# A change to a kernel

A Trainium2 kernel in raw Bass. Each change is traced through the code before it is run; then its result is given, and at the end why.

## The inputs

From the reference program:

~~~python
kernel_name = 'mk_prb_d1_jaxref_r8_1df775'
_drawn_inputs = setup_inputs
def setup_inputs(seed: int=0):
    np.random.seed(seed)
    _w = jnp.asarray
    def _L0_attn_setup():
        import jax, jax.numpy as jnp
        import numpy as np
        B, T, D, H = (4, 256, 128, 16)
        HD = D // H
        EPS = 1e-05
        NEG = 10000000000.0
        key = jax.random.key(seed)
        k1, k2, k3 = jax.random.split(key, 3)
        return {'target': jax.random.normal(k1, (B, T, D), dtype=jnp.float32), 'w_qkv': jax.random.normal(k2, (D, 3 * D), dtype=jnp.float32) * 0.02, 'w_proj': jax.random.normal(k3, (D, D), dtype=jnp.float32) * (0.02 / np.sqrt(24.0)), 'b_proj': jnp.zeros((D,), dtype=jnp.float32), 'ln_gamma': jnp.ones((D,), dtype=jnp.float32), 'ln_beta': jnp.zeros((D,), dtype=jnp.float32)}
    _L0_attn_in = _L0_attn_setup()
    def _L0_ffn_setup():
        import jax, jax.numpy as jnp
        import numpy as np
        E, D, MULT, K = (8, 128, 4, 2)
        B, S = (4, 256)
        H = MULT * D
        key = jax.random.key(seed)
        k0, k1, k2, k3 = jax.random.split(key, 4)
        x = jax.random.normal(k0, (B, S, D), dtype=jnp.float32)
        Wr = jax.random.normal(k1, (E, D), dtype=jnp.float32) * D ** (-0.5)
        W1 = jax.random.normal(k2, (E, D, H), dtype=jnp.float32) * D ** (-0.5)
        b1 = jnp.zeros((E, H), dtype=jnp.float32)
        W2 = jax.random.normal(k3, (E, H, D), dtype=jnp.float32) * H ** (-0.5)
        b2 = jnp.zeros((E, D), dtype=jnp.float32)
        return {'x': x, 'Wr': Wr, 'W1': W1, 'b1': b1, 'W2': W2, 'b2': b2}
    _L0_ffn_in = _L0_ffn_setup()
    _d = {'L0_attn_target': _L0_attn_in['target'], 'L0_attn_w_qkv': _L0_attn_in['w_qkv'], 'L0_attn_w_proj': _L0_attn_in['w_proj'], 'L0_attn_b_proj': _L0_attn_in['b_proj'], 'L0_attn_ln_gamma': _L0_attn_in['ln_gamma'], 'L0_attn_ln_beta': _L0_attn_in['ln_beta'], 'L0_ffn_Wr': _L0_ffn_in['Wr'], 'L0_ffn_W1': _L0_ffn_in['W1'], 'L0_ffn_b1': _L0_ffn_in['b1'], 'L0_ffn_W2': _L0_ffn_in['W2'], 'L0_ffn_b2': _L0_ffn_in['b2']}
    _x0 = _d['L0_attn_target']
    _d['L0_attn_target'] = jax.random.normal(jax.random.fold_in(jax.random.key(seed), 1), (32, 256, 128), dtype=_x0.dtype)
    del _x0
    return _d
def setup_inputs(seed=0):
    import zlib
    import numpy as np
    out = dict(_drawn_inputs(seed))
    spreads = {'L0_attn_b_proj': (0.0, 0.1),
     'L0_attn_ln_gamma': (1.0, 0.2),
     'L0_attn_ln_beta': (0.0, 0.1),
     'L0_ffn_b1': (0.0, 0.544),
     'L0_ffn_b2': (0.0, 0.371)}
    factors = {'L0_attn_w_qkv': 8.0, 'L0_attn_w_proj': 8.0}
    for name, (base, spread) in spreads.items():
        noise = np.random.default_rng([zlib.crc32(name.encode()), seed]).standard_normal(out[name].shape)
        drawn = base * np.exp(spread * noise) if base else spread * noise
        out[name] = jnp.asarray(drawn.astype(out[name].dtype))
    for name, factor in factors.items():
        out[name] = (out[name] * factor).astype(out[name].dtype)
    return out
~~~

## The kernel

This version passes the check below. Parts that the changes do not touch are left out, as marked.

~~~python
from contextlib import ExitStack
import concourse.bass as bass
from concourse import mybir
F32 = mybir.dt.float32
F16 = mybir.dt.float16
BF16 = mybir.dt.bfloat16
I32 = mybir.dt.int32
U32 = mybir.dt.uint32
ALU = mybir.AluOpType
ACT = mybir.ActivationFunctionType
AX = mybir.AxisListType
P = 128
def attention_and_moe(nc, x, w_qkv, w_proj, b_proj, gamma, beta, w_router, w1, b1, w2, b2, out):
    B, T, D = x.shape
    E, _, HID = w1.shape
    H = 16
    HD = D // H
    QT = T // P
    NT = B * QT
    HC = HID // P
    G, J = 4, 4
    ROWS = P // J
    SHIFT_ROW = 3
    LN_EPS = 1e-5
# ... lines 25 to 27 left out
    S = 2 * P
    NS = B * T * 2 // S + E
    SW = D + 5
    NOWHERE = float(1 << 29)
    CHUNKS = 4
    TC = NT // CHUNKS
    assert D == P and QT == 2 and HD == 8 and G * J == H and ROWS == 4 * HD
    ctx = ExitStack()
    with ctx:
        def sb(name, shape, dt=F32):
            return ctx.enter_context(nc.sbuf_tensor(name, shape, dt))
        def sem(name):
            return ctx.enter_context(nc.semaphore(name))
        qk_rows = nc.dram_tensor("qk_rows", [2, 2, P, 4, T], F16).ap()
        parts_dram = nc.dram_tensor("parts_dram", [2 * B * T + NS * S, D], F32).ap()
        x_slots = nc.dram_tensor("x_slots", [NS * S, SW], F32).ap()
# ... lines 44 to 57 stand in the diff
        beta_bc = sb("beta_bc", [P, D])
        head_edge = sb("head_edge", [P, H])
        is_edge = sb("is_edge", [P, 1])
        stats = sb("stats", [P, NT, 6])
        mean = sb("mean", [P, NT])
        var = sb("var", [P, NT])
# ... lines 64 to 72 stand in the diff
        v_aug = sb("v_aug", [P, 2, QT, H, 32])
        shift = sb("shift", [P, QT, J, G])
        shift_T = sb("shift_T", [H, T], F16)
# ... lines 76 to 81 left out
        x2 = sb("x2", [P, QT, D])
        st2 = sb("st2", [P, QT, 6])
        mv2 = sb("mv2", [P, QT, 2])
        rstd2 = sb("rstd2", [P, QT])
        y2 = sb("y2", [P, QT, D])
        PIECES = E
        piece = (pieces_f32[:, 0, :], pieces_f32[:, 1, :])
        others, place, rank, prob = (probs[:, u, 0:NT * E].rearrange("p (t e) -> p t e", e=E) for u in range(4))
        is_top16, key16 = (probs[:, 4, NT * E // 2 * u:NT * E // 2 * (u + 1)].bitcast(BF16).rearrange("p (t e) -> p t e", e=E) for u in range(2))
        pick16 = probs[:, 5, 0:NT * E].bitcast(BF16).rearrange("p (c t e) -> p c t e", c=2, e=E)
        top = sb("top", [P, 2, NT])
# ... lines 93 to 112 left out
        packed_i = sb("packed_i", [P, 2, RUNS], I32)
        slot = sb("slot", [P, 2, NT])
# ... lines 115 to 121 stand in the diff
        b2_twice = sb("b2_twice", [2, E, D])
        b2_high, b2_parts = (split[:, 4 * u:4 * u + 4, :].rearrange("p r q -> p (r q)").rearrange("p (e d) -> p e d", e=E)
# ... lines 124 to 137 left out
        wide = [ctx.enter_context(nc.psum_tensor(f"wide{i}", [P, 1024], F32)) for i in range(2)]
        logits = wide[0][:, 0:NT * E].rearrange("p (t e) -> p t e", e=E)
        bank = {n: ctx.enter_context(nc.psum_tensor(f"bank_{n}", [P, 512], F32)) for n in ("maxA", "maxB", "head", "misc")}
        x_loaded = [sem(f"x_loaded{c}") for c in range(2 * CHUNKS)]
        weights_loaded = sem("weights_loaded")
        consts = sem("consts")
        prep = sem("prep")
        var_ready = sem("var_ready")
        rstd_ready = sem("rstd_ready")
        moments_ready = sem("moments_ready")
# ... lines 148 to 160 stand in the diff
        qk_hi_ready = sem("qk_hi_ready")
        qk_high_ready = sem("qk_high_ready")
# ... lines 163 to 167 left out
        xpb_ready = sem("xpb_ready")
        st2_ready = sem("st2_ready")
# ... lines 170 to 175 stand in the diff
        fill_ready = sem("fill_ready")
        slots_filled = sem("slots_filled")
        less_top = sem("less_top")
        exp_router = sem("exp_router")
# ... lines 180 to 202 left out
        PROJECT, MAXIMA, SOFT, FINISH, LAST = range(5)
        SEND = SOFT
        STAGES = 5
        USES = [
# ... lines 207 to 209 left out
            ("maxB", "m5", MAXIMA), ("wide1", "s1", SOFT), ("misc", "oT0", FINISH),
            ("maxA", "m6", MAXIMA), ("maxB", "m7", MAXIMA), ("wide0", "s2", SOFT),
            ("misc", "oT1", FINISH), ("maxA", "m8", MAXIMA), ("maxB", "m9", MAXIMA),
            ("head", "onT", FINISH), ("wide1", "s3", SOFT), ("maxA", "m10", MAXIMA),
# ... lines 214 to 220 stand in the diff
        def has(s, stage):
            return 0 <= s - stage < B if isinstance(s, int) else True
        def use(s, what):
            name = next(n for n, w, _ in USES if w == what)
            mine = [(w, h) for n, w, h in USES if n == name]
# ... lines 226 to 237 left out
        def full(eng, s, what):
            name, before = use(s, what)
            eng.wait_ge(filled[name], before + 1)
            return buf(name), emptied[name]
# ... lines 242 to 244 left out
        def later(eng, sem_, count, when):
            if when:
                eng.wait_ge(sem_, count)
        def beyond(s, n):
            return s > n if isinstance(s, int) else True
        def steps(eng, step, after=((), ()), first_tile=None, written_out=False):
# ... lines 251 to 257 stand in the diff
            if count:
                with eng.Fori(0, count // 2) as i:
                    for k in range(2):
                        step(i * 2 + (first_whole + k), k)
            for s in range(first_whole + count, B + STAGES - 1):
                if s == B + 2 and first_tile:
                    experts = first_tile()
                step(s, s % 2)
            return experts
# ... lines 267 to 270 left out
        def tiles(eng, step, load=True, experts=None, begun=0):
# ... lines 272 to 288 left out
        def sends(s, what):
# ... lines 290 to 292 left out
            else:
                places = ("m0", "s1", "s3") if (s - TAIL) % 2 == 0 else SEND_AFTER
                begin = 2 * (TAIL - SEND) + (5 * (s - TAIL) + 1) // 2
            return [t for u, t in enumerate(range(begin, begin + len(places))) if places[u] == what and 0 <= t < NT]
        def part_of(i, low):
            w, at = 2 * (2 * i // PIECES) + low, 2 * HID * (i % (PIECES // 2))
            return w_parts[:, w, at:at + 2 * HID]
# ... lines 300 to 309 stand in the diff
            else:
                eng.wait_ge(normed_dve, g - ACT_GROUPS + 1)
        block = ctx.enter_context(nc.Block())
        @block.sync
        def _(sp):
            xt = x.rearrange("b (t p) d -> p (b t) d", p=P)
# ... lines 316 to 336 stand in the diff
                kr = qk_rows[par, 1, :, :, :].rearrange("(g jd) t q -> (jd t) g q", g=G)
                for j in range(J):
                    rows = slice(ROWS * j, ROWS * (j + 1))
                    sp.dma_start(q_diag[rows, par, gs, j, :], qr[j, :, gs, :]).then_inc(half_loaded[h], 16)
                sp.dma_start(k_cat[:, par, gs, :], kr[:, gs, :]).then_inc(half_loaded[h], 16)
            def step(s, par):
# ... lines 343 to 346 left out
                if has(s, MAXIMA):
                    b = s - MAXIMA
                    if has(s - 1, SOFT):
                        name, before = use(s - 1, "s5")
                        sp.wait_ge(filled[name], before + 1)
# ... lines 352 to 357 stand in the diff
                    sp.wait_ge(qk_high_ready, s + 1)
                    sp.nop(nofuse=True)
                    sp.dma_start(qk_rows[par, :, :, :, :].rearrange("c p t q -> p c (t q)"),
# ... lines 361 to 367 left out
                if has(s, MAXIMA):
                    b = s - MAXIMA
                    made(sp, s, "shift")
                    sp.nop(nofuse=True)
# ... lines 372 to 377 stand in the diff
            sp.wait_ge(packing, EXPERTS_PACKED)
            def tile(s, k, experts):
                quad = k % 4
                if not first(s):
                    return
                later(sp, xg_used, s * 2 - 6, beyond(s, 3))
                sp.nop(nofuse=True)
                sp.dma_start(xg[:, quad, :, :], x_slots[bass.ds(s * S, S), :].rearrange("(t p) d -> p t d", p=P)).then_inc(xg_loaded[quad], 16)
# ... lines 386 to 389 left out
            for c in range(LAST_CHUNKS):
                if c >= PART_BUFS:
                    sp.wait_ge(out_ready, c - PART_BUFS + 1)
                sp.dma_start(parts[:, c % PART_BUFS, :, :], both[:, LC * c:LC * (c + 1), :]).then_inc(parts_loaded[c % PART_BUFS], 16)
# ... lines 394 to 400 stand in the diff
            pool.memset(ident16[:, :], 0.0).then_inc(consts, 1)
            pool.memset(mask16[:, :], 0.0).then_inc(consts, 1)
            pool.memset(half[:, :], -0.5).then_inc(consts, 1)
            pool.memset(ones[:, :], 1.0).then_inc(consts, 1)
# ... lines 405 to 422 left out
            pool.iota(xn_rows[:, :, D + 1], pattern=[[2 * P, NT]], base=0, channel_multiplier=2,
                      allow_small_or_imprecise_dtypes=True).then_inc(consts, 1)
            pool.memset(xn_rows[:, :, D + 3], 1.0).then_inc(consts, 1)
            pool.iota(minus_row[:, :], pattern=[[0, 1]], base=0, channel_multiplier=-1,
# ... lines 427 to 448 stand in the diff
                                            in_=xn_rows[:, t, :], in_offset=None).then_inc(sent[t % 2], 16)
            def mask(s, u):
# ... lines 451 to 462 left out
            def step(s, par):
                if isinstance(s, int) and s == SEND:
                    pool.wait_ge(slots_filled, 256)
                    pool.wait_ge(route, ROUTE_DONE)
                for _, what, stage_ in USES:
                    if what[0] == "s" and what != "shift" and has(s, SOFT):
                        mask(s, int(what[1:]))
                    for t in sends(s, what):
# ... lines 471 to 481 stand in the diff
            def tile(s, k, experts):
                if second(s):
                    of = (k - 2) % DEST_BUFS
                    pool.wait_ge(y_ready, s * 2 - 2)
                    pool.nop(nofuse=True)
                    for t in range(2):
                        pool.indirect_dma_start(out=parts_dram, out_offset=bass.IndirectOffsetOnAxis(ap=dest[:, of, t:t + 1].bitcast(U32), axis=0),
                                                in_=y[:, of % Y_BUFS, t, :], in_offset=None).then_inc(placed[of], 16)
            tiles(pool, tile, load=False)
        @block.scalar
        def _(act):
            act.dma_start(wqkv[:, :], w_qkv).then_inc(weights_loaded, 16)
            act.dma_start(wp[:, :], w_proj).then_inc(weights_loaded, 16)
            act.dma_start(wr[:, :], w_router).then_inc(weights_loaded, 16)
# ... lines 496 to 530 stand in the diff
                        pass
                    elif what == "qk":
                        ps, _ = full(act, s, what)
# ... lines 534 to 539 left out
                    elif what in ("o0", "o1"):
                        ps, empty = full(act, s, what)
                        half_ = int(what[1:])
                        act.activation(o_T[:, 2 * half_:2 * half_ + 2, :], ps[:, :], ACT.Copy).then_inc(empty, 1)
                    elif what == "onT":
                        copy(s, what, o_nT[:, :], T)
                    elif what == "shift":
# ... lines 547 to 554 stand in the diff
            def hidden(s, par, e, half_):
                act.wait_ge(h_filled, s * 2 + (half_ + 1))
                for c in range(HC // 2 * half_, HC // 2 * (half_ + 1)):
                    act.activation(hT[:, par, c, :], wide[par][:, S * c:S * (c + 1)], ACT.Gelu,
                                   bias=b1_all[:, bass.ds(e, 1), c:c + 1].rearrange("p a b -> p (a b)")).then_inc(h_ready, 1)
# ... lines 560 to 563 left out
            def tile(s, k, experts):
# ... lines 565 to 574 left out
                if second(s):
# ... lines 576 to 580 left out
                    for t in range(2):
                        act.activation(y[:, of % Y_BUFS, t, :], bank[("head", "maxB")[par]][:, D * t:D * (t + 1)], ACT.Copy,
                                       scale=chosen[:, of, t, 0:1]).then_inc(y_ready, 1)
            def first_tile():
                act.wait_ge(expert_weights, 32)
                act.wait_ge(packing, EXPERTS_PACKED)
# ... lines 587 to 592 stand in the diff
                act.wait_ge(out_ready, c + 1)
                act.dma_start(out.rearrange("b (t p) d -> p (b t) d", p=P)[:, LC * c:LC * (c + 1), :],
                              x_all[:, LC * c:LC * (c + 1), :]).then_inc(out_stored, 16)
            act.wait_ge(out_stored, 16 * LAST_CHUNKS)
        @block.vector
        def _(dve):
            V = nc.vector
            dve.wait_ge(consts, 23)
            V.tensor_reduce(is_edge[:, :], head_edge[:, :], axis=AX.X, op=ALU.max).then_inc(prep, 1)
            dve.wait_ge(prep, 1)
            V.tensor_scalar(split[:, 7, :], split[:, 7, :], is_edge[:, :], SHIFT_UNIT, ALU.add, ALU.mult).then_inc(prep, 1)
            def normalise_group(g):
# ... lines 605 to 642 stand in the diff
                route_count += 1
                ins.then_inc(route, 1)
# ... lines 645 to 649 left out
            def picks():
                nonlocal route_count
                then(V.tensor_copy(order16[:, :], order[:, :]))
                dve.wait_ge(logits_filled, 1)
                for c in range(2):
                    of = (logits, others)[c]
                    then(V.tensor_reduce(top[:, c, :], of[:, :, :], axis=AX.X, op=ALU.max))
                    then(V.tensor_tensor(is_top16[:, :, :], of[:, :, :], over_experts(top[:, c, :]), ALU.is_equal))
                    then(V.tensor_tensor(key16[:, :, :], is_top16[:, :, :], over_tiles(order16[:, :], NT), ALU.mult))
                    then(V.tensor_reduce(best[:, c, :], key16[:, :, :], axis=AX.X, op=ALU.max))
                    then(V.tensor_tensor(pick16[:, c, :, :], over_tiles(order16[:, :], NT), over_experts(best[:, c, :]), ALU.is_equal))
                    if c == 0:
                        then(V.scalar_tensor_tensor(out=others[:, :, :].rearrange("p t e -> p (t e)"),
                                                    in0=pick16[:, 0, :, :].rearrange("p t e -> p (t e)"), scalar=-FAR,
                                                    in1=wide[0][:, 0:NT * E], op0=ALU.mult, op1=ALU.add))
                assert route_count == ROUTE_PICKED + 1, route_count
# ... lines 666 to 739 left out
            def low_parts(s):
                ps, empty = full(dve, s, "qk")
                dve.wait_ge(qk_hi_ready, s + 1)
                V.tensor_tensor(split[:, 2:6:3, :], ps[:, :].rearrange("p (c q) -> p c q", c=2),
                                split[:, 0:5:4, :], ALU.subtract).then_inc(empty, 1)
                V.tensor_copy(split[:, 1:7:5, :], split[:, 0:5:4, :]).then_inc(qk_high_ready, 1)
            def add_and_measure(s):
# ... lines 747 to 752 stand in the diff
                    V.bn_stats(st2[:, t, :], x2[:, t, :]).then_inc(st2_ready, 1)
                dve.wait_ge(st2_ready, b * 2 + 2)
                dve.nop(nofuse=True)
                for t in range(QT):
                    V.bn_aggr(mv2[:, t, :], st2[:, t, :]).then_inc(mv2_ready, 1)
                dve.wait_ge(mv2_ready, b * 3 + 2)
# ... lines 759 to 774 stand in the diff
                        pass
                    elif what[0] == "m":
                        maximum(s, int(what[1:]))
                    elif what == "qk":
                        low_parts(s)
                    elif what[:2] == "oT":
                        normalise(s, int(what[2:]))
                        if what == "oT1" and isinstance(s, int) and s == B + 1:
                            split_b2()
                    elif what == "proj":
                        for i in pieces(s - 1) if isinstance(s, int) else ():
                            low_piece(i)
                        add_and_measure(s)
                    if what == LAST_AFTER and has(s, LAST):
                        last(s)
                if isinstance(s, int) and s == FINISH:
                    pack_experts()
# ... lines 792 to 812 left out
            def tile(s, k, experts):
                quad = k % 4
                par = quad % 2
                if first(s):
                    dve.wait_ge(xg_loaded[quad], (s - quad) * 4 + 16)
                    V.scalar_tensor_tensor(out=chosen[:, k, :, :], in0=xg[:, quad, :, D + 4:D + 5].to_broadcast([P, 2, 2]),
                                           scalar=padded_experts[:, bass.ds(s + 2, 1)], in1=xg[:, quad, :, D + 2:D + 4],
                                           op0=ALU.not_equal, op1=ALU.mult).then_inc(choosing, 1)
                    dve.wait_ge(choosing, s + 1)
                    V.tensor_tensor(chosen[:, k, :, :], chosen[:, k, :, :], xg[:, quad, :, D:D + 2], ALU.add).then_inc(xg_used, 1)
                    dve.wait_ge(xg_T_high, s + 1)
                    V.tensor_tensor(xgT[:, par, 1, :], bank[("maxA", "misc")[par]][:, 0:S], xgT[:, par, 0, :], ALU.subtract).then_inc(xg_T_ready, 1)
                    later(dve, placed[k], (s - k) * 4, beyond(s, DEST_BUFS - 1))
                    dve.wait_ge(xg_used, s * 2 + 1)
                    V.tensor_tensor(dest[:, k, :], chosen[:, k, :, 1], spare_row[:, bass.ds(s * 2, 2)], ALU.min).then_inc(xg_used, 1)
# ... lines 828 to 835 stand in the diff
                dve.wait_ge(parts_loaded[c % PART_BUFS], 16 * (c // PART_BUFS + 1))
                V.tensor_tensor(mine[:, :, 0:D], mine[:, :, 0:D], mine[:, :, D:2 * D], ALU.add).then_inc(parts_added, 1)
                dve.wait_ge(parts_added, c + 1)
                V.tensor_tensor(here, here, mine[:, :, 0:D], ALU.add).then_inc(out_ready, 1)
        @block.tensor
        def _(pe):
            M = nc.tensor.matmul
# ... lines 843 to 866 stand in the diff
                    for c in range(2):
                        last = M(wide[1][:, 512 * n_:512 * (n_ + 1)], counting[:, :], pick16[:, c, :, :].rearrange("p t e -> p (t e)"),
                                 start=(c == 0), stop=(c == 1))
                last.then_inc(route_counts, 1)
            def step(s, par):
# ... lines 872 to 896 left out
                def values(half_, of, count):
# ... lines 898 to 900 left out
                    for n_ in range(2):
                        g = 2 * half_ + n_
                        for kt in range(QT):
                            for j in range(J):
# ... lines 905 to 909 left out
                                last = M(dst, v_aug[:, of, kt, J * g + j, :], p_, start=(kt == 0), stop=(kt == 1),
                                         skip_group_check=True)
                    last.then_inc(fill_, 1)
# ... lines 913 to 925 stand in the diff
                    if t == 0:
                        made(pe, s, "o1")
                    for g in range(G):
                        last = nc.tensor.transpose(ps[:, P * g:P * (g + 1)], o_T[:, g, P * t:P * (t + 1)], ident[:, :])
# ... lines 930 to 950 left out
                for _, what, stage_ in USES:
# ... lines 952 to 970 left out
                    else:
                        {"qk": project_qk, "v": project_v, "shift": transpose_shifts,
                         "onT": transpose_normed, "proj": project_out}[what]()
# ... lines 974 to 980 stand in the diff
                e_2, e_1 = expert_of(experts, k, 2), expert_of(experts, k, 0)
                if first(s):
                    pe.wait_ge(xg_loaded[quad], (s - quad) * 4 + 16)
                    later(pe, xg_T_ready, s - 1, beyond(s, 1))
                    for t in range(2):
                        last = nc.tensor.transpose(bank[("maxA", "misc")[par]][:, P * t:P * (t + 1)], xg[:, quad, t, 0:D], ident[:, :])
# ... lines 987 to 1010 left out
            def first_tile():
# ... lines 1012 to 1014 left out
                pe.wait_ge(packing, EXPERTS_PACKED)
# ... lines 1016 to 1021 stand in the diff
_INS = {
# ... lines 1023 to 1040 left out
~~~

## The check

Each version is built for the chip and then run in the instruction-level simulator with its race detector on. The run must end, and the outputs must be finite and agree with the reference within bounds. A version can fail by a data race, a semaphore race, a deadlock, NaN or inf, wrong values, a read of memory that it has not written, or a refusal by the build. The simulator fills memory that was never written with NaN and refuses most reads of bytes that still belong to an earlier tile. The race detector takes semaphore waits and drains, with what follows from them, as order. Queue order serves between TensorE's matmuls and transposes, except in the row-tile case below; on another engine it does not order a compute instruction's write after an earlier compute instruction's read, whatever the distance. It also counts as data races, when nothing orders them, two engines on one PSUM bank and 32-partition quadrant, reads included; two matmuls from different row tiles of one tiling mode into one bank and quadrant; and two Pool instructions in which different Q7 cores both read or both write the same 16 partitions, the cores being counted from each operand's start partition. A wait on an engine's compute instruction covers its earlier compute instructions. Most reads of SBUF or PSUM bytes last written under another tensor's name are refused, padding included.

## Change 1, to the kernel above

~~~diff
--- before.py
+++ after.py
@@ -44,14 +44,15 @@
         x_all = sb("x_all", [P, NT, D])
         xn_rows = sb("xn_rows", [P, NT, SW])
         xn_all = xn_rows[:, :, 0:D]
-        xnT_all = sb("xnT_all", [P, NT * P])
+        xnT16 = sb("xnT16", [P, B, 2, T], F16)
         ident = sb("ident", [P, P])
         ident16 = sb("ident16", [P, P], F16)
         mask16 = sb("mask16", [P, P], F16)
         wqkv = sb("wqkv", [P, 3 * D])
         wp = sb("wp", [P, D])
+        w16 = sb("w16", [P, 2, 3 * D], F16)
         wr = sb("wr", [E, D])
-        wrT = sb("wrT", [P, 32])
+        wr16 = sb("wr16", [P, 2, E], F16)
         xgT_raw = sb("xgT_raw", [P, 4 * P])
         bproj_bc = sb("bproj_bc", [P, D])
         gamma_bc = sb("gamma_bc", [P, D])
@@ -64,9 +65,9 @@
         dev = sb("dev", [P, NT])
         rstd = sb("rstd", [P, NT])
         half = sb("half", [P, TC])
+        eps = sb("eps", [P, TC])
         offset = sb("offset", [P, NT])
         pieces_f32 = sb("pieces_f32", [P, 2, 8 * D])
-        xbT = sb("xbT", [P, 2, T])
         split = sb("split", [P, 2 * 4, T], F16)
         k_cat = sb("k_cat", [P, 2, G, T], F16)
         q_diag = sb("q_diag", [P, 2, G, J, T], F16)
@@ -115,7 +116,7 @@
         slot_i = sb("slot_i", [P, NT, 2], U32)
         fill = sb("fill", [P, NS * S // P // 16, SW])
         past = fill[:, :, :].rearrange("p r d -> p (r d)")[:, 0:NS * E].rearrange("p (t e) -> p t e", e=E)
-        w_parts = xnT_all[:, 0:2 * E * HID].bitcast(F16).rearrange("p (w x) -> p w x", w=4)
+        w_parts = xnT16[:, :, :, :].rearrange("p b w q -> p (b w q)").rearrange("p (w x) -> p w x", w=4)
         w1_parts = w_parts[:, 0:2, :].rearrange("p w (e h) -> p w e h", e=E)
         w2_parts = w_parts[:, 2:4, :].rearrange("p w (e c d) -> p w e c d", e=E, c=HC)
         b1_all = sb("b1_all", [P, E, HC])
@@ -148,13 +149,16 @@
         normed_act = sem("normed_act")
         normed_dve = sem("normed_dve")
         xnT_filled = sem("xnT_filled")
-        xnT_ready = sem("xnT_ready")
+        x_high = sem("x_high")
+        x_low = sem("x_low")
+        w_high = sem("w_high")
+        w_low = sem("w_low")
         wrT_filled = sem("wrT_filled")
-        wrT_ready = sem("wrT_ready")
+        wr_high = sem("wr_high")
+        wr_low = sem("wr_low")
         logits_filled = sem("logits_filled")
         filled = {n: sem(f"filled_{n}") for n in ("wide0", "wide1", "maxA", "maxB", "head", "misc")}
         emptied = {n: sem(f"emptied_{n}") for n in filled}
-        xbT_ready = sem("xbT_ready")
         piece_loaded = [sem(f"piece_loaded{u}") for u in range(2)]
         piece_high = sem("piece_high")
         piece_low = sem("piece_low")
@@ -170,6 +174,7 @@
         mv2_ready = sem("mv2_ready")
         rstd2_ready = sem("rstd2_ready")
         y2_ready = sem("y2_ready")
+        y2_scaled = sem("y2_scaled")
         offset_ready = sem("offset_ready")
         res_ready = sem("res_ready")
         expert_weights = sem("expert_weights")
@@ -214,7 +219,7 @@
             ("wide0", "s4", SOFT), ("maxB", "m11", MAXIMA), ("head", "o0", SOFT),
             ("misc", "shift", MAXIMA), ("wide1", "s5", SOFT), ("head", "proj", FINISH),
         ]
-        LAST_AFTER, COPY_AFTER, SUM_AFTER, SEND_AFTER = "shift", "m8", "s0", ("m0", "s2")
+        LAST_AFTER, SUM_AFTER, SEND_AFTER = "shift", "s0", ("m0", "s2")
         TAIL = 24
         assert (TAIL - STAGES + 1) % 2 == 0
         SCORES = [(0, (0,)), (0, (1,)), (1, (0, 1)), (0, (2,)), (0, (3,)), (1, (2, 3))]
@@ -251,7 +256,7 @@
             experts = None
             first_whole = STAGES - 1 if not written_out else TAIL
             count = TAIL - first_whole
-            for s in range(first_whole):
+            for s in range(1, first_whole):
                 step(s, s % 2)
                 for other in after[s] if s < len(after) else ():
                     other()
@@ -300,10 +305,20 @@
         def second(s):
             return s >= 2 if isinstance(s, int) else True
         GROUPS = NT // 4
-        ACT_GROUPS = 10
+        ACT_GROUPS = 12
+        ROUTER_SCALE = 64.0
+        BETA_PARTS = 8
         ROUTE_PICKED = 11
         EXPERTS_PACKED = 16
         ROUTE_DONE = 38
+        MOMENTS = [(0, 8), (8, 16), (16, 32), (32, 48), (48, 64)]
+        assert NT == 64 and 4 * ACT_GROUPS == MOMENTS[-1][0]
+        EARLY_AFTER = 4
+        TRANSPOSED = ("maxA", "maxB", "head")
+        def transposed(g):
+            return bank[TRANSPOSED[g % 3]]
+        def part_of_group(g, w):
+            return xnT16[:, 2 * g:2 * g + 2, w, :]
         def wait_normed(eng, g):
             if g < ACT_GROUPS:
                 eng.wait_ge(normed_act, g + 1)
@@ -316,21 +331,20 @@
             for c in range(2 * CHUNKS):
                 cols = slice(c * TC // 2, (c + 1) * TC // 2)
                 sp.dma_start(x_all[:, cols, :], xt[:, cols, :]).then_inc(x_loaded[c], 16)
-            sp.wait_ge(fill_ready, 1)
-            xs = x_slots.rearrange("(c p r) d -> c p (r d)", c=16, p=P)
-            for c in range(16):
-                sp.dma_start(xs[c, :, :], fill[:, :, :].rearrange("p r d -> p (r d)")).then_inc(slots_filled, 16)
-            with nc.allow_non_contiguous_dma(reason="biases by hidden unit, once"):
-                sp.dma_start(b1_all[:, :, :], b1.rearrange("e (c p) -> p e c", p=P)).then_inc(expert_weights, 16)
-            sp.dma_start(b2_twice[:, :, :], b2.rearrange("(o e) d -> o e d", o=1).to_broadcast([2, E, D])).then_inc(expert_weights, 16)
             def load_piece(i):
                 w = w1[2 * i:2 * i + 2].rearrange("e p h -> p e h") if i < PIECES // 2 else \
                     w2[2 * i - PIECES:2 * i + 2 - PIECES].rearrange("e (c p) d -> p (e c) d", p=P)
                 sp.dma_start(piece[i % 2].rearrange("p (a b) -> p a b", b=w.shape[2]), w).then_inc(piece_loaded[i % 2], 16)
-            sp.wait_ge(logits_filled, 1)
-            for i in range(2):
-                load_piece(i)
-            sp.wait_ge(consts, 28)
+            def fill_slots():
+                sp.wait_ge(fill_ready, 1)
+                xs = x_slots.rearrange("(c p r) d -> c p (r d)", c=16, p=P)
+                for c in range(16):
+                    sp.dma_start(xs[c, :, :], fill[:, :, :].rearrange("p r d -> p (r d)")).then_inc(slots_filled, 16)
+                with nc.allow_non_contiguous_dma(reason="biases by hidden unit, once"):
+                    sp.dma_start(b1_all[:, :, :], b1.rearrange("e (c p) -> p e c", p=P)).then_inc(expert_weights, 16)
+                sp.dma_start(b2_twice[:, :, :], b2.rearrange("(o e) d -> o e d", o=1).to_broadcast([2, E, D])).then_inc(expert_weights, 16)
+                for i in range(2):
+                    load_piece(i)
             def load_half(b, par, h):
                 gs = slice(2 * h, 2 * h + 2)
                 qr = qk_rows[par, 0, :, :, :].rearrange("(g j d) t q -> j (d t) g q", g=G, j=J)
@@ -352,6 +366,8 @@
                     sp.wait_ge(rows_stored, b * 16 + 16)
                     sp.nop(nofuse=True)
                     load_half(b, 1 - par, 1)
+                if isinstance(s, int) and s == MAXIMA:
+                    fill_slots()
                 if has(s, PROJECT):
                     made(sp, s, "qk")
                     sp.nop(nofuse=True)
@@ -372,6 +388,9 @@
                     for j in range(J):
                         row = ROWS * j + SHIFT_ROW
                         sp.dma_start(q_diag[row:row + 1, 1 - par, :, j, :], shift_T[G * j:G * (j + 1), :]).then_inc(shift_loaded, 16)
+            sp.wait_ge(consts, 25)
+            step(0, 0)
+            sp.wait_ge(consts, 28)
             steps(sp, step)
             for u in range(2):
                 sp.wait_ge(sent[u], 32 * (NT // 2))
@@ -394,7 +413,7 @@
         @block.gpsimd
         def _(pool):
             pool.memset(head_edge[:, :], 0.0).then_inc(consts, 1)
-            pool.memset(wrT[:, :], 0.0).then_inc(consts, 1)
+            pool.memset(eps[:, :], LN_EPS).then_inc(consts, 1)
             pool.memset(padded_experts[:, :], 0.0).then_inc(consts, 1)
             pool.memset(split[:, :, :], 0.0).then_inc(consts, 1)
             pool.memset(ident[:, :], 0.0).then_inc(consts, 1)
@@ -427,22 +446,26 @@
                       allow_small_or_imprecise_dtypes=True).then_inc(consts, 1)
             pool.iota(spare_row[:, :], pattern=[[P, NS * 2]], base=2 * B * T, channel_multiplier=1,
                       allow_small_or_imprecise_dtypes=True).then_inc(consts, 1)
-            for c in range(CHUNKS):
+            pool.memset(fill[:, :, :], 0.0).then_inc(consts, 1)
+            pool.wait_ge(consts, 24)
+            pool.memset(fill[:, :, D + 1], NOWHERE).then_inc(fill_ready, 1)
+            pool.memset(q_diag[:, 0, :, :, :], 0.0).then_inc(consts, 1)
+            for c, (begin, end) in enumerate(MOMENTS):
                 pool.wait_ge(var_ready, c + 1)
-                cols = slice(c * TC, (c + 1) * TC)
-                pool.tensor_tensor(rstd[:, cols], var[:, cols], half[:, :], ALU.pow).then_inc(rstd_ready, 1)
-                if c == 0:
-                    pool.memset(fill[:, :, :], 0.0).then_inc(consts, 1)
-                    pool.wait_ge(consts, 24)
-                    pool.memset(fill[:, :, D + 1], NOWHERE).then_inc(fill_ready, 1)
-                if c < 2:
-                    pool.memset(q_diag[:, c, :, :, :], 0.0).then_inc(consts, 1)
+                pool.tensor_tensor(rstd[:, begin:end], var[:, begin:end], half[:, 0:end - begin], ALU.pow).then_inc(rstd_ready, 1)
+                if c == 1:
+                    pool.wait_ge(w_high, 1)
+                    pool.tensor_tensor(w16[:, 1, :], wqkv[:, :], w16[:, 0, :], ALU.subtract).then_inc(w_low, 1)
+                    pool.memset(q_diag[:, 1, :, :, :], 0.0).then_inc(consts, 1)
                 elif c == 2:
                     pool.memset(v_aug[:, :, :, :, :], 0.0).then_inc(consts, 1)
                     pool.wait_ge(consts, 27)
                     pool.memset(v_aug[:, :, :, :, HD:HD + 1], 1.0).then_inc(consts, 1)
-            wait_normed(pool, ACT_GROUPS - 1)
-            wait_normed(pool, GROUPS - 1)
+            for c in range(BETA_PARTS):
+                tiles_ = slice(NT // BETA_PARTS * c, NT // BETA_PARTS * (c + 1))
+                wait_normed(pool, 2 * c + 1)
+                pool.tensor_tensor(x_all[:, tiles_, :], x_all[:, tiles_, :],
+                                   beta_bc[:, :].rearrange("p (o d) -> p o d", o=1).to_broadcast([P, NT // BETA_PARTS, D]), ALU.add).then_inc(offset_ready, 1)
             def send_tile(t):
                 for c in range(2):
                     pool.indirect_dma_start(out=x_slots, out_offset=bass.IndirectOffsetOnAxis(ap=slot_i[:, t, c:c + 1], axis=0),
@@ -471,11 +494,13 @@
                         send_tile(t)
                     if what == SUM_AFTER and has(s, FINISH):
                         sums(s)
+                if has(s, LAST):
+                    b = s - LAST
+                    pool.wait_ge(y2_scaled, b * QT + QT)
+                    mine = x_all[:, b * QT:(b + 1) * QT, :]
+                    pool.tensor_tensor(mine, mine, y2[:, :, :], ALU.add).then_inc(res_ready, 1)
                 if has(s, FINISH):
                     b = s - FINISH
-                    mine = x_all[:, bass.ds(b * QT, QT), :]
-                    pool.tensor_tensor(mine, mine, beta_bc[:, :].rearrange("p (o d) -> p o d", o=1).to_broadcast([P, QT, D]),
-                                       ALU.add).then_inc(offset_ready, 1)
                     pool.wait_ge(mv2_ready, b * 3 + 3)
                     pool.tensor_tensor(rstd2[:, :], mv2[:, :, 1], half[:, 0:QT], ALU.pow).then_inc(rstd2_ready, 1)
             steps(pool, step, written_out=True)
@@ -496,35 +521,23 @@
             act.dma_start(bproj_bc[:, :], b_proj.rearrange("(o d) -> o d", o=1).to_broadcast([P, D])).then_inc(weights_loaded, 16)
             act.dma_start(gamma_bc[:, :], gamma.rearrange("(o d) -> o d", o=1).to_broadcast([P, D])).then_inc(weights_loaded, 16)
             act.dma_start(beta_bc[:, :], beta.rearrange("(o d) -> o d", o=1).to_broadcast([P, D])).then_inc(weights_loaded, 16)
+            act.wait_ge(weights_loaded, 96)
+            act.activation(w16[:, 0, :], wqkv[:, :], ACT.Copy).then_inc(w_high, 1)
             act.wait_ge(wrT_filled, 1)
-            act.activation(wrT[:, 0:E], bank["head"][:, 0:E], ACT.Copy).then_inc(wrT_ready, 1)
-            def copy_group(g):
+            act.activation(wr16[:, 0, :], bank["head"][:, 0:E], ACT.Copy, scale=ROUTER_SCALE).then_inc(wr_high, 1)
+            def high_group(g):
                 act.wait_ge(xnT_filled, g + 1)
-                act.activation(xnT_all[:, g * (4 * P):(g + 1) * (4 * P)], bank[("maxA", "maxB")[g % 2]][:, :], ACT.Copy).then_inc(xnT_ready, 1)
-            for g in range(GROUPS):
-                if g < ACT_GROUPS:
-                    act.wait_ge(moments_ready, g // (GROUPS // CHUNKS) + 1)
-                    for t in range(4 * g, 4 * g + 4):
-                        ins = act.activation(xn_all[:, t, :], x_all[:, t, :], ACT.Identity, bias=offset[:, t:t + 1], scale=rstd[:, t:t + 1])
-                    ins.then_inc(normed_act, 1)
-                if g > 0:
-                    copy_group(g - 1)
-            copy_group(GROUPS - 1)
+                act.activation(part_of_group(g, 0), transposed(g)[:, :].rearrange("p (b q) -> p b q", b=2), ACT.Copy).then_inc(x_high, 1)
             def exp_of_logits():
                 act.wait_ge(less_top, 2)
-                act.activation(prob[:, :, :], prob[:, :, :], ACT.Exp).then_inc(exp_router, 1)
-                act.activation(top[:, 1, :], top[:, 1, :], ACT.Exp).then_inc(exp_router, 1)
+                act.activation(prob[:, :, :], prob[:, :, :], ACT.Exp, scale=1.0 / ROUTER_SCALE).then_inc(exp_router, 1)
+                act.activation(top[:, 1, :], top[:, 1, :], ACT.Exp, scale=1.0 / ROUTER_SCALE).then_inc(exp_router, 1)
             def copy(s, what, dst, cols, rows=P, scale=1.0):
                 ps, empty = full(act, s, what)
                 act.activation(dst, ps[0:rows, 0:cols], ACT.Copy, scale=scale).then_inc(empty, 1)
             def exp(s, u):
                 ps, empty = full(act, s, f"s{u}")
                 act.activation(probs[:, u, :], ps[:, :], ACT.Exp, scale=SCALE).then_inc(empty, 1)
-            def copy_in(s, par):
-                if has(s - 1, MAXIMA):
-                    full(act, s - 1, "v")
-                act.activation(xbT[:, par, :], xnT_all[:, bass.ds(s * T, T)], ACT.Copy).then_inc(xbT_ready, 1)
-            act.wait_ge(xnT_ready, GROUPS)
             def step(s, par):
                 for _, what, stage_ in USES:
                     if not has(s, stage_):
@@ -547,8 +560,12 @@
                         copy(s, what, shift_T[:, :], T, rows=H, scale=1.0 / SHIFT_UNIT)
                     elif what[0] == "s":
                         exp(s, int(what[1:]))
-                    if what == COPY_AFTER and has(s, PROJECT):
-                        copy_in(s, par)
+                if has(s, LAST):
+                    b = s - LAST
+                    act.wait_ge(rstd2_ready, b * 1 + 1)
+                    act.wait_ge(y2_ready, b * QT + QT)
+                    for t in range(QT):
+                        act.activation(y2[:, t, :], y2[:, t, :], ACT.Copy, scale=rstd2[:, t:t + 1]).then_inc(y2_scaled, 1)
                 for i in pieces(s):
                     act.wait_ge(piece_loaded[i % 2], 16 * (i // 2 + 1))
                     act.activation(part_of(i, 0), piece[i % 2], ACT.Copy).then_inc(piece_high, 1)
@@ -587,6 +604,18 @@
                 experts = experts_of(act, 0)
                 tile(0, 0, experts)
                 return experts
+            for g in range(GROUPS):
+                if g < ACT_GROUPS:
+                    if 4 * g in [begin for begin, _ in MOMENTS]:
+                        act.wait_ge(moments_ready, [begin for begin, _ in MOMENTS].index(4 * g) + 1)
+                    for t in range(4 * g, 4 * g + 4):
+                        ins = act.activation(xn_all[:, t, :], x_all[:, t, :], ACT.Identity, bias=offset[:, t:t + 1], scale=rstd[:, t:t + 1])
+                    ins.then_inc(normed_act, 1)
+                if g > 0:
+                    high_group(g - 1)
+                if g == EARLY_AFTER:
+                    step(0, 0)
+            high_group(GROUPS - 1)
             experts = steps(act, step, after=((), (exp_of_logits,)), first_tile=first_tile)
             tiles(act, tile, experts=experts, begun=1)
             for c in range(LAST_CHUNKS):
@@ -605,38 +634,44 @@
                 for t in range(4 * g, 4 * g + 4):
                     ins = V.tensor_scalar(xn_all[:, t, :], x_all[:, t, :], mean[:, t:t + 1], rstd[:, t:t + 1], ALU.subtract, ALU.mult)
                 ins.then_inc(normed_dve, 1)
-            def offsets(c):
-                cols = slice(c * TC, (c + 1) * TC)
-                dve.wait_ge(rstd_ready, c + 1)
-                V.scalar_tensor_tensor(out=offset[:, cols], in0=mean[:, cols], scalar=-1.0, in1=rstd[:, cols],
-                                       op0=ALU.mult, op1=ALU.mult).then_inc(moments_ready, 1)
-            count = 2
-            for c in range(CHUNKS):
-                for h in range(2):
-                    dve.wait_ge(x_loaded[2 * c + h], 16)
-                    for t in range(c * TC + h * TC // 2, c * TC + (h + 1) * TC // 2):
-                        V.bn_stats(stats[:, t, :], x_all[:, t, :]).then_inc(prep, 1)
-                count += TC
-                dve.wait_ge(prep, count)
-                cols = slice(c * TC, (c + 1) * TC)
+            def low_group(g):
+                dve.wait_ge(x_high, g + 1)
+                V.tensor_tensor(part_of_group(g, 1), transposed(g)[:, :].rearrange("p (b q) -> p b q", b=2), part_of_group(g, 0),
+                                ALU.subtract).then_inc(x_low, 1)
+            def low_router():
+                dve.wait_ge(wr_high, 1)
+                V.scalar_tensor_tensor(out=wr16[:, 1, :], in0=bank["head"][:, 0:E], scalar=ROUTER_SCALE, in1=wr16[:, 0, :],
+                                       op0=ALU.mult, op1=ALU.subtract).then_inc(wr_low, 1)
+            def tiles_moments(begin, end):
+                for t in range(begin, end):
+                    if t % 8 == 0:
+                        dve.wait_ge(x_loaded[t // 8], 16)
+                    V.bn_stats(stats[:, t, :], x_all[:, t, :]).then_inc(prep, 1)
+            prep_count = 2
+            def moments(c):
+                nonlocal prep_count
+                begin, end = MOMENTS[c]
+                cols = slice(begin, end)
+                prep_count += end - begin
+                dve.wait_ge(prep, prep_count)
                 me, mo, se, so = (stats[:, cols, k] for k in (1, 4, 2, 5))
-                V.tensor_tensor(mean[:, cols], me, mo, ALU.add).then_inc(prep, 1)
                 V.tensor_tensor(dev[:, cols], me, mo, ALU.subtract).then_inc(prep, 1)
                 V.tensor_tensor(var[:, cols], se, so, ALU.add).then_inc(prep, 1)
-                dve.wait_ge(prep, count + 3)
+                V.tensor_tensor(mean[:, cols], me, mo, ALU.add).then_inc(prep, 1)
+                dve.wait_ge(prep, prep_count + 1)
                 V.tensor_tensor(dev[:, cols], dev[:, cols], dev[:, cols], ALU.mult).then_inc(prep, 1)
-                V.tensor_scalar(mean[:, cols], mean[:, cols], 0.5, None, ALU.mult).then_inc(prep, 1)
-                dve.wait_ge(prep, count + 5)
+                dve.wait_ge(prep, prep_count + 4)
                 V.scalar_tensor_tensor(out=var[:, cols], in0=dev[:, cols], scalar=D / 4.0, in1=var[:, cols],
                                        op0=ALU.mult, op1=ALU.add).then_inc(prep, 1)
-                dve.wait_ge(prep, count + 6)
-                V.tensor_scalar(var[:, cols], var[:, cols], 1.0 / D, LN_EPS, ALU.mult, ALU.add).then_inc(var_ready, 1)
-                count += 6
-                if c > 0:
-                    offsets(c - 1)
-            offsets(CHUNKS - 1)
-            for g in range(ACT_GROUPS, GROUPS):
-                normalise_group(g)
+                dve.wait_ge(prep, prep_count + 5)
+                V.scalar_tensor_tensor(out=var[:, cols], in0=var[:, cols], scalar=1.0 / D, in1=eps[:, 0:end - begin],
+                                       op0=ALU.mult, op1=ALU.add).then_inc(var_ready, 1)
+                prep_count += 5
+            def offsets(c):
+                cols = slice(*MOMENTS[c])
+                dve.wait_ge(rstd_ready, c + 1)
+                V.scalar_tensor_tensor(out=offset[:, cols], in0=mean[:, cols], scalar=-0.5, in1=rstd[:, cols],
+                                       op0=ALU.mult, op1=ALU.mult).then_inc(moments_ready, 1)
             route_count = 0
             def then(ins):
                 nonlocal route_count
@@ -747,6 +782,8 @@
                 b = s - FINISH
                 ps, empty = full(dve, s, "proj")
                 dve.wait_ge(xpb_ready, b * 1 + 1)
+                if has(s, LAST):
+                    dve.wait_ge(y2_ready, (s - LAST) * QT + QT)
                 V.tensor_tensor(x2[:, :, :], ps[:, 0:QT * D].rearrange("p (t d) -> p t d", t=QT), xpb[:, :, :], ALU.add).then_inc(empty, 1)
                 made(dve, s, "proj")
                 for t in range(QT):
@@ -759,16 +796,10 @@
                 V.tensor_scalar(mv2[:, :, 1], mv2[:, :, 1], LN_EPS, None, ALU.add).then_inc(mv2_ready, 1)
             def last(s):
                 b = s - LAST
+                later(dve, res_ready, b * 1, beyond(s, LAST))
                 for t in range(QT):
                     V.scalar_tensor_tensor(out=y2[:, t, :], in0=x2[:, t, :], scalar=mv2[:, t, 0:1], in1=gamma_bc[:, :],
                                            op0=ALU.subtract, op1=ALU.mult).then_inc(y2_ready, 1)
-                dve.wait_ge(rstd2_ready, b * 1 + 1)
-                dve.wait_ge(offset_ready, b * 1 + 1)
-                for t in range(QT):
-                    dve.wait_ge(y2_ready, b * 2 + (t + 1))
-                    mine = x_all[:, bass.ds(b * QT + t, 1), :].rearrange("p a d -> p (a d)")
-                    V.scalar_tensor_tensor(out=mine, in0=y2[:, t, :], scalar=rstd2[:, t:t + 1], in1=mine,
-                                           op0=ALU.mult, op1=ALU.add).then_inc(res_ready, 1)
             def step(s, par):
                 for _, what, stage_ in USES:
                     if not has(s, stage_):
@@ -828,8 +859,45 @@
                 if hides(s):
                     low_hidden(s - 1, 1 - par, 0)
                     low_hidden(s - 1, 1 - par, 1)
-            steps(dve, step, after=((picks,), (places,)), first_tile=lambda: tile(0, 0, None))
+            tiles_moments(0, 8)
+            moments(0)
+            tiles_moments(8, 12)
+            low_router()
+            offsets(0)
+            tiles_moments(12, 16)
+            moments(1)
+            tiles_moments(16, 24)
+            offsets(1)
+            tiles_moments(24, 32)
+            moments(2)
+            low_group(0)
+            tiles_moments(32, 40)
+            offsets(2)
+            low_group(1)
+            tiles_moments(40, 48)
+            moments(3)
+            low_group(2)
+            tiles_moments(48, 56)
+            offsets(3)
+            low_group(3)
+            step(0, 0)
+            tiles_moments(56, 64)
+            moments(4)
+            low_group(4)
+            dve.wait_ge(rstd_ready, 5)
+            cols = slice(*MOMENTS[4])
+            V.tensor_scalar(mean[:, cols], mean[:, cols], 0.5, None, ALU.mult).then_inc(prep, 1)
+            prep_count += 1
+            dve.wait_ge(prep, prep_count)
+            for g in range(ACT_GROUPS, GROUPS):
+                normalise_group(g)
+                low_group(g - ACT_GROUPS + 5)
+            for g in range(GROUPS - ACT_GROUPS + 5, GROUPS):
+                low_group(g)
+            picks()
+            steps(dve, step, after=((), (places,)), first_tile=lambda: tile(0, 0, None))
             tiles(dve, tile, load=False, begun=1)
+            dve.wait_ge(res_ready, B)
             for c in range(LAST_CHUNKS):
                 mine = parts[:, c % PART_BUFS, :, :]
                 here = x_all[:, LC * c:LC * (c + 1), :]
@@ -843,24 +911,15 @@
             pe.wait_ge(weights_loaded, 96)
             pe.wait_ge(consts, 23)
             nc.tensor.transpose(bank["head"][:, 0:E], wr[:, :], ident[0:E, 0:E]).then_inc(wrT_filled, 1)
-            pe.wait_ge(wrT_ready, 1)
+            PRODUCTS = ((0, 0), (0, 1), (1, 0))
             def router(g):
-                pe.wait_ge(xnT_ready, g + 1)
+                pe.wait_ge(x_low, g + 1)
                 for t in range(4 * g, 4 * g + 4):
-                    last = M(logits[:, t, :], xnT_all[:, P * t:P * (t + 1)], wrT[:, 0:E], start=True, stop=True, skip_group_check=True)
+                    for n_, (xp, wp_) in enumerate(PRODUCTS):
+                        last = M(logits[:, t, :], xnT16[:, t // 2, xp, P * (t % 2):P * (t % 2 + 1)], wr16[:, wp_, :],
+                                 start=(n_ == 0), stop=(n_ == 2), skip_group_check=True)
                 if g == GROUPS - 1:
                     last.then_inc(logits_filled, 1)
-            for g in range(GROUPS):
-                wait_normed(pe, g)
-                if g > 1:
-                    pe.wait_ge(xnT_ready, g - 1)
-                ps = bank[("maxA", "maxB")[g % 2]]
-                for u in range(4):
-                    last = nc.tensor.transpose(ps[:, P * u:P * (u + 1)], xn_all[:, 4 * g + u, :], ident[:, :])
-                last.then_inc(xnT_filled, 1)
-                if g > 0:
-                    router(g - 1)
-            router(GROUPS - 1)
             def count_picks():
                 pe.wait_ge(route, ROUTE_PICKED + 1)
                 for n_, counting in enumerate((after16, ones16)):
@@ -913,13 +972,16 @@
                 def project_qk():
                     ps, fill_ = room(pe, s, "qk")
                     for c in range(2):
-                        last = M(ps[:, T * c:T * (c + 1)], wqkv[:, D * c:D * (c + 1)], xnT_all[:, bass.ds(s * T, T)], start=True, stop=True)
+                        for n_, (wp_, xp) in enumerate(PRODUCTS):
+                            last = M(ps[:, T * c:T * (c + 1)], w16[:, wp_, D * c:D * (c + 1)],
+                                     xnT16[:, bass.ds(s, 1), xp, :].rearrange("p a q -> p (a q)"), start=(n_ == 0), stop=(n_ == 2))
                     last.then_inc(fill_, 1)
                 def project_v():
-                    pe.wait_ge(xbT_ready, s * 1)
                     ps, fill_ = room(pe, s, "v")
                     for t in range(QT):
-                        last = M(ps[:, D * t:D * (t + 1)], xbT[:, 1 - par, P * t:P * (t + 1)], wqkv[:, 2 * D:3 * D], start=True, stop=True)
+                        for n_, (xp, wp_) in enumerate(PRODUCTS):
+                            last = M(ps[:, D * t:D * (t + 1)], xnT16[:, bass.ds(s - 1, 1), xp, P * t:P * (t + 1)].rearrange("p a q -> p (a q)"),
+                                     w16[:, wp_, 2 * D:3 * D], start=(n_ == 0), stop=(n_ == 2))
                     last.then_inc(fill_, 1)
                 def transpose_sums(t):
                     ps, fill_ = room(pe, s, f"oT{t}")
@@ -974,7 +1036,6 @@
             def all_emptied(names):
                 for name in names:
                     pe.wait_ge(emptied[name], B * sum(n == name for n, _, _ in USES))
-            PRODUCTS = ((0, 0), (0, 1), (1, 0))
             def tile(s, k, experts):
                 quad = k % 4
                 par = quad % 2
@@ -1016,6 +1077,23 @@
                 experts = experts_of(pe, 0)
                 tile(0, 0, experts)
                 return experts
+            for g in range(GROUPS):
+                wait_normed(pe, g)
+                if g > 2:
+                    pe.wait_ge(x_low, g - 2)
+                elif g == 2:
+                    pe.wait_ge(wr_low, 1)
+                for u in range(4):
+                    last = nc.tensor.transpose(transposed(g)[:, P * u:P * (u + 1)], xn_all[:, 4 * g + u, :], ident[:, :])
+                last.then_inc(xnT_filled, 1)
+                if g > 0:
+                    if g == 1:
+                        pe.wait_ge(wr_low, 1)
+                    router(g - 1)
+                if g == EARLY_AFTER - 1:
+                    pe.wait_ge(w_low, 1)
+                    step(0, 0)
+            router(GROUPS - 1)
             experts = steps(pe, step, after=((), (count_picks,)), first_tile=first_tile)
             all_emptied(filled)
             tiles(pe, tile, experts=experts, begun=1)
~~~

### Trace

1. Hunks in order.
- Tensors: `xnT_all`, `wrT`, `xbT` go; `xnT16` [P,32,2,256] F16, `w16`, `wr16`, `eps` come. `w_parts` is re-viewed over `xnT16`.
- Semaphores: `x_high`, `x_low`, `w_high`, `w_low`, `wr_high`, `wr_low`, `y2_scaled` come.
- `steps` starts at 1; `COPY_AFTER` goes. `MOMENTS`, three transpose banks (maxA, maxB, head), `ACT_GROUPS` 12.
- Sync: `fill_slots` moves into step 1; step 0 runs after `consts` 25.
- Pool: memsets reordered, `w16` low part, beta added up front, residual add in LAST.
- Scalar: high parts, early `step(0, 0)`, y2 scaling, exp scale 1/64.
- Vector: new moments schedule, low parts, `picks()` before steps, shorter `last`.
- Tensor: three-product matmuls, early step 0.

2. Bytes of the view. `xnT16` is 32·2·256·2 = 32768 bytes per partition, as `xnT_all` was (8192·4). Flat it holds 16384 F16, so `w=4` gives rows of 4096 = E·HID. Batch b occupies F16 elements 512b to 512b+511, as before. Net growth is w16 3072 + wr16 32 + eps 64 − xbT 2048 − wrT 128 = 992 bytes. The whole total cannot be formed.

3. `consts`. `eps` replaces the `wrT` memset, so 23 stands. Then fill 24, q_diag 0 25, q_diag 1 26, v_aug 27, ones 28. Pool's waits on 24 and 27 each follow the matching memset. Sync step 0 waits 25, which covers q_diag parity 0; later steps wait 28. Is the Scalar write of `v_aug` in step 1 ordered? The c=2 memsets precede Pool's fourth `rstd_ready`; `offsets(3)` waits for it, and Scalar waits `moments_ready` 4 at g=8. Ordered.

4. Moments counts. `prep_count` starts at 2. c=0 waits 10 after eight `bn_stats`; dev, var, mean, dev², var give 11 to 15. Waits 11 (dev), 14 (dev², which covers var), 15 (var). c=1: tiles 8..11 and 12..15, wait 23, ending at 28. c=2 waits 44, ending 49; c=3 waits 65, ending 70; c=4 waits 86, ending 91; the halving of mean makes 92. No other prep increment falls between. `mean` is a sum; `offset` uses −0.5, and the Vector groups halve it first. `x_loaded[t // 8]` matches eight-tile DMAs. Scalar's g = 0, 2, 4, 8 wait 1, 2, 3, 4. `half` and `eps` have 16 columns, the widest chunk.

5. Transposes and banks. For g=3 into maxA the Tensor queue waits `x_low` 1, meaning group 0 is read; g=15 waits 13, meaning group 12. The Vector low part waits `x_high`, so the Scalar read precedes it and no two engines meet in a bank. Head first holds the router transpose; g=2 waits `wr_low` 1, after both reads. Router matmuls run three per tile, the first with start. As the Trainium skill's PSUM page states, start clears the bank's bits and not its data, so finished tiles keep their sums and the next two products add. The same holds for qk and v, whose groups are sequential.

6. Bank of early qk. The `USES` line for qk is left out. Transposes take maxA, maxB and head, logits take wide0, and qk fills 512 columns. Misc is the free one-bank buffer; a conflict would need an unprinted line to say otherwise.

7. Deadlock in the prologue? PE g=0 and g=1 transposes, `wr_low`, then router(0) needs `x_low` 1. Vector reaches `low_group(0)` after `offsets(1)`, which needs Pool c=1. Pool c=0 posts rstd 1 on `var_ready` 1, and c=1 posts rstd 2 before waiting `w_high`, which Scalar posts first of all. Then `low_group(1)` needs x_high 2 (Scalar g=2, moments 2), and `low_group(2)` needs x_high 3 at g=3. PE g=3: transposes, router(2) at x_low 3, `w_low`, step 0. `low_group(3)` needs x_high 4 at Scalar g=4, which needs moments 3 = `offsets(2)`, already issued. Scalar step 0 follows and needs only qk filled; Vector step 0 needs qk and `qk_hi_ready`. No cycle.

8. The end of the prologue. g=12..15 normalise with low groups 5..8 between, then 9..15. `low_group(8)` needs PE's g=8, which waits x_low 6 = `low_group(5)`. PE g=12 waits normed_dve 1 and x_low 10. `low_group(12)` follows the four normalisations. `router(15)` waits x_low 16, then `picks()` gets `logits_filled`. Closed.

9. `w16`. Scalar writes the high part after weights 96, Pool the low part after `w_high`, and PE waits `w_low`. Pool reads SBUF only. The beta add's `beta_bc` is covered by the same chain through `w_high`.

10. Beta and x_all. Pool waits `wait_normed(2c+1)`: 1,3,..11 on Scalar, 13 and 15 on Vector. The tiles 8c..8c+7 are groups 2c and 2c+1, so normalising reads are done, and those waits follow `bn_stats`. Could `sums`, left out, take x_all for `xpb`? Before, beta was also put into x_all and the final result adds x_all outside the second norm; attention works on the normalised rows, so `xpb` from xn fits. The printed lines cannot prove it.

11. y2 in LAST. Batch 0: Vector writes y2 (`y2_ready` 2), Scalar waits it and `rstd2_ready` 1, scales in place (`y2_scaled` 2), Pool waits 2 and adds (`res_ready` 1). Batch 1's `last` waits res 1, so y2 is free. The loop starts at s=4 with a wait on 0, harmless. Pool rewrites `rstd2` only after `y2_scaled`, so Scalar has read it. `x2` and `mv2` are rewritten after the new `y2_ready` wait. Pool's residual add after its beta add: a later Pool increment, `rstd2_ready`, reaches Scalar and returns by `y2_scaled`, so it is ordered. Pool is written out, so integer slices are legal. Vector waits `res_ready` 32 before the final sums; Pool gives exactly 32.

12. Cycle there? Pool's LAST wait needs the end of Scalar's step s, which needs masks that Pool issued earlier in that step. Vector's res wait in step s needs only Pool's step s−1. None.

13. v now reads batch s−1 at step s while pieces overwrite `xnT16`. High parts touch batches up to 7 and 16..23. Low part 7 touches 30 and 31, read last by v in step 32. `pieces` is left out. Low pieces stand before proj, the last use of a step; Vector has by then waited on PE's fills such as oT1, which cover an earlier v. Low parts 4 to 6 fit similarly if about one piece goes per step. Unproven, but nothing printed breaks it.

14. `fill_slots` in step 1. It waits `rows_stored` 16 (step 0) and `fill_ready`. Pool needs `slots_filled` 256 only at step 2. `past` shares fill, but its writer had to wait for the DMAs before as well; that line is left out. Vector's `places` comes after its own step 1, and Sync's fill depends on nothing beyond it. Closed for deadlock.

15. Values. Logits times 64 are undone by `scale=1.0 / ROUTER_SCALE` in both exps; comparisons keep order. The scale lifts the router's low part clear of most F16 underflow. Dropped low·low products are near 2^-22. `FAR` is not printed; scaled logits are a few hundred.

16. Nothing printed fails. The riskiest access is the direct v read of `xnT16` beside the piece writes, closed as far as visible by the waits on PE's later fills before `low_piece`. The y2 hand-over is closed by `later(dve, res_ready, b * 1, beyond(s, LAST))`. The forecast is a pass, with the rest of the risk in the left-out lines.

Verdict before the run: it passes the check (chance of passing: 80 in 100).

### Result

The version passed the check.

## Why change 1 passed

A near version failed with a data race:

~~~text
RaceCondition: Single-core race (core 0)
WRITE(x2) without proper synchronization with prior op READ(x2) which is DVE instruction #263, but this WRITE is only synchronized with DVE instructions through #262.
Prior Instruction I-4045 : DVE TensorScalarPtr wait:S[res_ready]>=R[DVE_tmp_3974] out=[dt.float32@y2_set:[[256, 128], [1, 128]]] in=[dt.float32@x2_set:[[256, 128], [1, 128]], dt.float32@mv2_set:[[4, 128], [1, 1]], dt.float32@gamma_bc_set:[[128, 128], [1, 128]]] op0=AluOpType.subtract reverse0=False op1=AluOpType.mult reverse1=False apply_transpose=False is_tensor_scalar_addr=False is_scalar_tensor_tensor=True is_tensor_tensor_scan=False negate_second_output=False  update:S[y2_ready]++1
[cut]
~~~

From that version to this one:

~~~diff
--- before.py
+++ after.py
@@ -783,4 +783,6 @@
                 ps, empty = full(dve, s, "proj")
                 dve.wait_ge(xpb_ready, b * 1 + 1)
+                if has(s, LAST):
+                    dve.wait_ge(y2_ready, (s - LAST) * QT + QT)
                 V.tensor_tensor(x2[:, :, :], ps[:, 0:QT * D].rearrange("p (t d) -> p t d", t=QT), xpb[:, :, :], ALU.add).then_inc(empty, 1)
                 made(dve, s, "proj")
~~~

The easiest place to break is Vector's reuse of `x2`. At step s, `last(s)` runs after "shift" and issues two `scalar_tensor_tensor` reads of `x2`. In the same step, after "proj", `add_and_measure(s)` overwrites all of `x2`.

The kernel before change 1 waited on Vector for `y2_ready` at `b * 2 + (t + 1)` before its residual add, and that wait also covered the reads. Change 1 moves the scaling to Scalar and the add to Pool, so those waits leave. The return signal, `res_ready`, is next awaited on Vector by the following step's `last`, after the overwrite.

The line that keeps it right is `dve.wait_ge(y2_ready, (s - LAST) * QT + QT)`: 2 at s=4 and 4 at s=5, exactly the count once both reads are done.

The near version lacks only that wait and its `has` test. Its message names a READ of `x2` by DVE #263, I-4045, which waits on `res_ready` and increments `y2_ready`, while the write is ordered only through #262. That is likely the t=0 read in `last` against the add in `add_and_measure`; the message does not print the writer.

The deciding rule is the check's, borne out by the message: Vector's queue order does not order a write after an earlier read. What a chip would do without the wait was not run.

The trace in hindsight. The forecast was right. Step 11 decided it: "x2 and mv2 are rewritten after the new y2_ready wait", the wait that the near version lacks.

Step 2 is false: "w16 3072" should be 1536 bytes (2·384·2), and "Net growth" of "992 bytes" should be a fall of 544 (1536 + 32 + 64 − 2048 − 128). The other counts recompute as stated.

Step 6 guessed misc for qk. Step 10 rested on the unprinted `sums`, step 13 on `pieces`, and step 14 on the writer of `past`. The pass settles those doubts for the simulator only.

To carry over. When a later operation moves from Vector to other engines, check whether the waits removed with it also ordered Vector's own reads before Vector's next overwrite of the same buffer, and that the replacement wait comes before that overwrite in the same step.
